# A change to a kernel

A Trainium2 kernel in raw Bass. Each change is traced through the code before it is run; then its result is given, and at the end why.

## The inputs

From the reference program:

~~~python
kernel_name = 'mk_adaln_d1_jaxref_r8_7c14a1'
~~~

The reference program's inputs, by name, type and shape:

~~~text
L0_attn_x: float32 [8, 512, 128]
L0_attn_A: float32 [64, 64]
L0_attn_Bw: float32 [64, 128]
L0_attn_Bb: float32 [64]
L0_attn_Cw: float32 [128, 64]
L0_attn_Cb: float32 [128]
L0_attn_Dw: float32 [128, 128]
L0_attn_Db: float32 [128]
L0_attn_W_ih: float32 [384, 128]
L0_attn_b_ih: float32 [384]
L0_attn_W_hh: float32 [384, 128]
L0_attn_b_hh: float32 [384]
L0_attn_proj_w: float32 [128, 128]
L0_attn_proj_b: float32 [128]
L0_attn_gate_w: float32 [2, 128]
L0_attn_gate_b: float32 [2]
L0_ffn_gate_w: float32 [8, 128]
L0_ffn_w1: float32 [8, 128, 512]
L0_ffn_b1: float32 [8, 512]
L0_ffn_w2: float32 [8, 512, 128]
L0_ffn_b2: float32 [8, 128]
L0_c: float32 [8, 128]
L0_wmod: float32 [128, 768]
~~~

## The kernel

This version passes the check below. Parts that the changes do not touch are left out, as marked.

~~~python
import concourse.bass as bass
from concourse import mybir
from contextlib import ExitStack
F32 = mybir.dt.float32
BF16 = mybir.dt.bfloat16
I32 = mybir.dt.int32
U32 = mybir.dt.uint32
ALU = mybir.AluOpType
ACT = mybir.ActivationFunctionType
AX = mybir.AxisListType
P = 128
B = 8
T = 16
NT = 32
SSM = 64
E = 8
FC = 4
EPS = 1e-5
BANK = 512
R_WIDE, N_WIDE, Z_WIDE, S_WIDE = 16, 32, 48, 128
HW = 64
KB = 3
W_HH, W_IH, W_B, W_DG = 0, 3 * P, 6 * P, 7 * P
W_PROJ = W_DG + P + 2
W_ROUTE = W_PROJ + P
W_MOD = W_ROUTE + E
W_ALL = W_MOD + 6 * P
BI_ALL = 2 * P + 2
CB_N, CB_IH, CB_HH = 0, 2, 5
CB_ALL = 8
C_ID, C_SCORE = 0, P
C_ALL = C_SCORE + E
Y_S, Y_G, Y_R = 0, P, P + 2
SEED_STEPS = 6
BIAS_STEPS = 9
SIZE = [6, 6, 6, 6, 5, 3]
NG = len(SIZE)
FIRST = [sum(SIZE[:k]) for k in range(NG)]
GMAX = max(SIZE)
SMAX = GMAX + E - 1
SLOT0 = [sum(SIZE[:k]) + k * (E - 1) for k in range(NG + 1)]
NSLOT = SLOT0[NG]
DISPATCH_STEPS = 10
PLACE_STEPS = 5
BLOCKS = -(-(E * GMAX + E - 1) // FC) * FC
NBUF = 4
RING = 12
W_EXP = 2 * FC * P + FC + P
BUSY_EARLY = (3, 4, 5, 6, 7, 9, 10, 14, 15)
BUSY_LATE = (1, 2, 3, 4, 5, 6, 7, 8, 9, 10, 14, 15)
LATE = 26
def group_of_tile(j):
    return max(k for k in range(NG) if FIRST[k] <= j)
def group_of_slot(n):
    return max(k for k in range(NG) if SLOT0[k] <= n)
def last_tile(k):
    return FIRST[k] + SIZE[k] - 1
def place_at(j, n):
    if n < 2:
        return (j + 2) * T - 1
    return (j + 2) * T + (n - 2 if j + 2 < NT else 0)
def dispatch_at(k, n):
    at = (last_tile(k) + 2) * T
    return at + (2 + n if at < NT * T else 1 + n // 3)
def scatter_at(j):
    return (j + 2) * T + (4 if j + 2 < NT else 0)
def rows_at(k):
    return dispatch_at(k, DISPATCH_STEPS - 1) + 1
# ... lines 69 to 81 left out
        for what in todo:
# ... lines 83 to 95 left out
PAIR_AT, X_AT, Y_AT = schedule()
Y_STEP = {n: u for u, n in Y_AT.items()}
# ... lines 98 to 111 left out
GATHER_AT, FINAL_AT = final_steps()
U_END = max(FINAL_AT.values()) + 4
def adaln_kernel(nc, x, silu_in, weights, ssm_weights, w1, b1, w2, b2, col_bias, bias_a, bias_b,
                 bias_const, const, out):
    ctx = ExitStack()
    with ctx:
        def sb(name, shape, dt=F32):
            return ctx.enter_context(nc.sbuf_tensor(name, shape, dt))
        def bank(name):
            return ctx.enter_context(nc.psum_tensor(name, [P, 512], F32))
        def sem(name):
            return ctx.enter_context(nc.semaphore(name))
        x_sb = sb("x_sb", [P, NT * P])
        w_sb = sb("w_sb", [P, W_ALL])
        ws_sb = sb("ws_sb", [P, 2 * P])
        w_all = sb("w_all", [P, E, W_EXP])
        wx = sb("wx", [P, NBUF, W_EXP])
        wx1, wx2 = wx[:, :, 0:FC * P], wx[:, :, FC * P:2 * FC * P]
        bx1, bx2 = wx[:, :, 2 * FC * P:2 * FC * P + FC], wx[:, :, 2 * FC * P + FC:W_EXP]
        cb_sb = sb("cb_sb", [P, CB_ALL])
        gate_bias = sb("gate_bias", [P, 3])
        r_seed = sb("r_seed", [P, P])
        n_seed = sb("n_seed", [P, 2 * P])
        zs_seed = sb("zs_seed", [P, 2 * P])
        const_sb = sb("const_sb", [P, C_ALL])
        ba_sb = sb("ba_sb", [KB, BI_ALL])
        bb_sb = sb("bb_sb", [KB, BI_ALL])
        bc_sb = sb("bc_sb", [KB, KB])
        part_f = sb("part_f", [KB, BI_ALL])
        part_b = sb("part_b", [KB, BI_ALL], BF16)
# ... lines 142 to 150 left out
        zeros = sb("zeros", [P, BANK])
# ... lines 152 to 166 left out
        h1T = sb("h1T", [P, 2, P])
# ... lines 168 to 188 left out
        before = sb("before", [P, P], BF16)
# ... lines 190 to 210 left out
        xs_sb = sb("xs_sb", [P, NBUF, P])
        xT = sb("xT", [P, 2, P])
        hid_a = sb("hid_a", [P, 2, P])
        hid_b = sb("hid_b", [P, 2, P])
        y_sb = sb("y_sb", [P, NBUF, P])
        yg = sb("yg", [P, 4, P])
        fin_g = sb("fin_g", [P, P])
        o_sb = sb("o_sb", [P, 2, P])
        nr_bank = [bank("nr_bank0"), bank("nr_bank1")]
        zs_bank = bank("zs_bank")
        hid_bank = [bank("hid_bank_a"), bank("hid_bank_b")]
        y_bank, x_bank = bank("y_bank"), bank("x_bank")
        work = bank("work")
        rows = [nc.dram_tensor(f"rows{g}", (BLOCKS * P, P), F32) for g in range(3)]
        c_loaded, s_loaded, m_loaded = sem("c_loaded"), sem("s_loaded"), sem("m_loaded")
        x0_loaded, w_loaded, x_loaded = sem("x0_loaded"), sem("w_loaded"), sem("x_loaded")
        bias_loaded = sem("bias_loaded")
        bias_step, ones_set, ws_cleared = sem("bias_step"), sem("ones_set"), sem("ws_cleared")
        ct_sig_done, ct_done, ct_ready = sem("ct_sig_done"), sem("ct_done"), sem("ct_ready")
        mod_filled, mod_copied, mod_step, mod_ready = (
            sem("mod_filled"), sem("mod_copied"), sem("mod_step"), sem("mod_ready"))
        s_ready, bank_filled, w_all_loaded = sem("s_ready"), sem("bank_filled"), sem("w_all_loaded")
        state_zeroed, zeros_set, ring_cleared = sem("state_zeroed"), sem("zeros_set"), sem("ring_cleared")
        h_hist_ready, s_hist_ready = sem("h_hist_ready"), sem("s_hist_ready")
        r_ready, z_ready, rn_ready, s_fac_ready = sem("r_ready"), sem("z_ready"), sem("rn_ready"), sem("s_fac_ready")
        sig_ready = sem("sig_ready")
        r_seeded, n_seeded, zs_seeded, seed_step = sem("r_seeded"), sem("n_seeded"), sem("zs_seeded"), sem("seed_step")
        pre_n_ready, hs_ready, tanh_ready, h_ready = (
            sem("pre_n_ready"), sem("hs_ready"), sem("tanh_ready"), sem("h_ready"))
        ve1_done, ve2_done, rs1_ready, rs2_ready = sem("ve1_done"), sem("ve2_done"), sem("rs1_ready"), sem("rs2_ready")
        ln1_step, h1_ready = sem("ln1_step"), sem("h1_ready")
        h1T_filled, h1T_ready = sem("h1T_filled"), sem("h1T_ready")
        y_filled, gates_ready, yr_ready, mix_ready = (
# ... lines 244 to 252 left out
        scattered, xs_loaded = [sem(f"scattered{g}") for g in range(3)], [sem(f"xs_loaded{b}") for b in range(NBUF)]
        wx_loaded = [sem(f"wx_loaded{b}") for b in range(NBUF)]
        y_stored = [sem(f"y_stored{b}") for b in range(NBUF)]
        yg_loaded = [sem(f"yg_loaded{b}") for b in range(4)]
        x_filled, xT_ready = sem("x_filled"), sem("xT_ready")
        w1a_ready, w1b_ready, relu_a_ready, relu_b_ready = (
            sem("w1a_ready"), sem("w1b_ready"), sem("relu_a_ready"), sem("relu_b_ready"))
        w2_done, y_ready, fin_step, o_ready, stored = (
            sem("w2_done"), sem("y_ready"), sem("fin_step"), sem("o_ready"),
            [sem("stored0"), sem("stored1")])
        def ge(eng, s, n):
            if n > 0:
                eng.wait_ge(s, n)
        def exists(tile):
            return 0 <= tile < NT
        def steps(step):
            for u in range(U_END):
                step(u, u // T, u // T % 2, u % T)
        def below(n, b, m):
            return len(range(b, n, m)) if n > b else 0
        def r_cols(q, t, width=B):
            return nr_bank[1 - q][:, 2 * P + t * B:2 * P + t * B + width]
        def n_pairs(q, t, width=B):
            return nr_bank[q][:, 2 * t * B:2 * (t * B + width)].rearrange("p (b k) -> p b k", k=2)
        def h_of(q, t, width=B):
            return h_ring[:, q, t, 0:3 * width].rearrange("p (b m) -> p b m", m=3)[:, :, 2]
        def z_cols(g, width=B):
            at = 2 * P + g % (2 * T) * B
            return zs_bank[:, at:min(at + width, 4 * P)]
        def s_cols(g, rows=P, width=B):
            at = g % (2 * T) * B
            return zs_bank[0:rows, at:at + width]
        def zs_tile(c):
            at = c % 2 * P
            return zs_bank[:, :].rearrange("p (g n) -> p g n", g=2)[:, :, at:at + P]
        mod_sa, mod_ca, mod_ga, mod_sb, mod_cb, mod_gb = (mod[:, k * P:(k + 1) * P] for k in range(6))
        ident = const_sb[:, C_ID:C_ID + P]
        ones_tok = ones_bf[0:KB, :]
        block = ctx.enter_context(nc.Block())
        @block.sync
        def _(eng):
# ... lines 294 to 296 left out
            eng.dma_start(const_sb[:, :], const[:, :]).then_inc(s_loaded, 16)
            eng.dma_start(w_sb[:, 0:W_MOD], weights[:, 0:W_MOD]).then_inc(w_loaded, 16)
            eng.wait_ge(ws_cleared, 1)
            eng.dma_start(ws_sb[0:SSM, 0:SSM], ssm_weights[:, 0:SSM]).then_inc(w_loaded, 16)
# ... lines 301 to 305 left out
            for part, at, n in ((w1, 0, FC * P), (w2, FC * P, FC * P), (b1, 2 * FC * P, FC), (b2, 2 * FC * P + FC, P)):
                eng.dma_start(w_all[:, :, at:at + n],
                              part[:, :].rearrange("p (e n) -> p e n", e=E)).then_inc(w_all_loaded, 16)
            eng.wait_ge(zeros_set, 1)
            def zero_rows(g):
                eng.dma_start(rows[g].ap().rearrange("(p s r) d -> p s (r d)", p=P, r=FC),
                              zeros[:, :].unsqueeze(1).to_broadcast([P, BLOCKS // FC, BANK])
                              ).then_inc(rows_zeroed[g], 16)
            def blocks(k):
                return rows[k % 3].ap().rearrange("(s p) d -> p s d", p=P)
            zero_rows(0)
            def load_expert(n):
# ... lines 318 to 323 left out
                e = eng.value_load(expert[0:1, k, s:s + 1], min_val=0, max_val=E - 1)
                eng.dma_start(wx[:, b:b + 1, :], w_all[:, bass.ds(e, 1), :]).then_inc(wx_loaded[b], 16)
                if s == 0:
                    eng.wait_ge(scattered[k % 3], 16 * sum(SIZE[i] for i in range(k % 3, k + 1, 3)))
                at = eng.value_load(place[0:1, k, s:s + 1], min_val=0, max_val=BLOCKS - 1)
                eng.dma_start(xs_sb[:, b:b + 1, :], blocks(k)[:, bass.ds(at, 1), :]).then_inc(xs_loaded[b], 16)
            def store_y(n):
                k, b = group_of_slot(n), n % NBUF
                s = n - SLOT0[k]
                ge(eng, y_ready, n + 1)
                at = eng.value_load(place[0:1, k, s:s + 1], min_val=0, max_val=BLOCKS - 1)
                eng.dma_start(blocks(k)[:, bass.ds(at, 1), :], y_sb[:, b:b + 1, :]).then_inc(y_stored[b], 16)
            load_at = {}
            for n in range(NSLOT):
# ... lines 338 to 342 left out
            def step(u, c, q, t):
                if t == 0 and c in (2, 6):
                    ge(eng, h_ready, u)
                    zero_rows(1 if c == 2 else 2)
                for n in load_at.get(u, []):
                    load_expert(n)
                if u - 1 in Y_AT:
                    store_y(Y_AT[u - 1])
                for j in range(NT):
                    if u == FINAL_AT[j] + 3:
                        ge(eng, o_ready, j + 1)
                        eng.dma_start(out[:, j * P:(j + 1) * P], o_sb[:, j % 2, :]).then_inc(stored[j % 2], 16)
# ... lines 355 to 358 left out
        def _(eng):
            eng.memset(zeros[:, :], 0.0).then_inc(zeros_set, 1)
            eng.memset(ws_sb[:, :], 0.0).then_inc(ws_cleared, 1)
            eng.memset(half[:, :], -0.5).then_inc(zeros_set, 1)
            eng.memset(eps[:, :], EPS).then_inc(zeros_set, 1)
            eng.memset(nhn[:, :, :, :], 0.0).then_inc(state_zeroed, 1)
            eng.memset(r_fac[:, :, :, 0], 0.0).then_inc(state_zeroed, 1)
            eng.memset(z_fac[:, :, :, 0], 0.0).then_inc(state_zeroed, 1)
            eng.memset(z_fac[:, :, :, 1], -1.0).then_inc(state_zeroed, 1)
            eng.memset(s_ring[:, 1, T - 1, :], 0.0).then_inc(state_zeroed, 1)
            eng.memset(s_ring[:, 0, :, :], 0.0).then_inc(state_zeroed, 1)
            nc.gpsimd.iota(order_i[:, :], [[1, P]], base=0, channel_multiplier=-1).then_inc(iota_set, 1)
            nc.gpsimd.iota(count_i[:, :], [[1, 16]], base=0, channel_multiplier=0).then_inc(iota_set, 1)
            nc.gpsimd.iota(block_i[:, :], [[P, E * GMAX]], base=0, channel_multiplier=0).then_inc(iota_set, 1)
            eng.wait_ge(zeros_set, 3)
            def rstd(j, mv, ve, rs, step, ve_done, ready):
                ge(eng, step, 3 * j + 2)
                ge(eng, ready, j)
                nc.gpsimd.tensor_tensor(ve[:, :], mv[:, 1:2], eps[:, :], ALU.add).then_inc(ve_done, 1)
                ge(eng, ve_done, j + 1)
                nc.gpsimd.tensor_tensor(rs[:, :], ve[:, :], half[:, :], ALU.pow).then_inc(ready, 1)
            def index(tensor, j):
                return bass.IndirectOffsetOnAxis(ap=tensor[:, j:j + 1], axis=0)
            def scatter(j):
                k = group_of_tile(j)
                if j == FIRST[k]:
                    eng.wait_ge(rows_zeroed[k % 3], 16)
                    if k >= 3:
                        for b in range(4):
                            ge(eng, yg_loaded[b], 16 * below(FIRST[k - 2], b, 4))
                eng.wait_ge(placed, PLACE_STEPS * (j + 1))
                nc.gpsimd.indirect_dma_start(rows[k % 3].ap(), index(pos, j),
                                             h2_ring[:, j % RING, :], None).then_inc(scattered[k % 3], 16)
            def gather(j):
                k = group_of_tile(j)
                for b in range(NBUF):
                    ge(eng, y_stored[b], 16 * below(SLOT0[k + 1], b, NBUF))
                ge(eng, o_ready, j - 3)
                nc.gpsimd.indirect_dma_start(yg[:, j % 4, :], None,
                                             rows[k % 3].ap(), index(pos, j)).then_inc(yg_loaded[j % 4], 16)
            rstd(0, mv1, ve1, rs1, ln1_step, ve1_done, rs1_ready)
            def step(u, c, q, t):
                if t == 0 and exists(c + 1):
                    rstd(c + 1, mv1, ve1, rs1, ln1_step, ve1_done, rs1_ready)
                if t == 6 and exists(c - 1):
                    rstd(c - 1, mv2, ve2, rs2, ln2_step, ve2_done, rs2_ready)
                for j in range(NT):
                    if u == scatter_at(j):
                        ge(eng, h_ready, min(u, NT * T))
                        scatter(j)
                    if u == GATHER_AT[j]:
                        ge(eng, h_ready, min(u, NT * T))
                        gather(j)
            steps(step)
        @block.scalar
        def _(eng):
            eng.dma_start(w_sb[:, W_MOD:], weights[:, W_MOD:]).then_inc(m_loaded, 16)
            eng.wait_ge(zeros_set, 1)
            def clear(ring, first, end, width):
                nc.scalar.copy(ring[:, 1, first:end, :], zeros[:, 0:width].unsqueeze(1).to_broadcast(
                    [P, end - first, width])).then_inc(ring_cleared, 1)
            clear(h_ring, 0, 8, 3 * HW)
            eng.wait_ge(c_loaded, 16)
# ... lines 422 to 424 left out
            for k in range(2):
# ... lines 426 to 428 left out
                nc.scalar.copy(mod[:, k * 3 * P:(k + 1) * 3 * P],
                               nr_bank[k][:, 0:3 * P]).then_inc(mod_copied, 1)
            def pre_transposed(j, q):
                ge(eng, h1T_filled, j + 1)
                nc.scalar.copy(h1T[:, q, :], work[:, 0:P]).then_inc(h1T_ready, 1)
            def seed_r(q):
                nc.scalar.copy(r_cols(q, 0, P), r_seed[:, :]).then_inc(r_seeded, 1)
            def seed_zs(q):
                nc.scalar.copy(zs_tile(q), zs_seed[:, :].rearrange("p (g n) -> p g n", g=2)).then_inc(zs_seeded, 1)
            def exponentials(j):
                ge(eng, ld_ready, j + 1)
                ge(eng, onehot_ready, j)
                nc.scalar.activation(sp[:, :], ld[:, :], ACT.Sigmoid).then_inc(sp_ready, 1)
                nc.scalar.activation(sn[:, :], ld[:, :], ACT.Sigmoid, scale=-1.0).then_inc(sp_ready, 1)
            def step(g, c, q, t):
                if 0 < g <= NT * T:
                    ge(eng, s_ready, g)
                    nc.scalar.activation(s_fac[0:SSM, 0, :], s_cols(g - 1, SSM), ACT.Copy)
                    nc.scalar.activation(s_fac[0:SSM, 1, :], s_cols(g - 1, SSM), ACT.Sigmoid).then_inc(s_fac_ready, 1)
                if exists(c):
                    ge(eng, r_ready, g + 1)
                    nc.scalar.activation(r_fac[:, t % 2, :, 1], r_cols(q, t),
                                         ACT.Sigmoid).then_inc(rn_ready, 1)
                    if t == 12 and exists(c - 1):
                        exponentials(c - 1)
                    ge(eng, z_ready, g + 1)
                    nc.scalar.activation(z_fac[:, t % 2, :, 2], z_cols(g), ACT.Sigmoid).then_inc(sig_ready, 1)
                    ge(eng, pre_n_ready, g + 1)
                    nc.scalar.activation(nhn[:, t % 2, :, 0:3:2],
                                         n_pairs(q, t)[:, :, 1:2].to_broadcast([P, B, 2]),
                                         ACT.Tanh).then_inc(tanh_ready, 1)
                    if t == 3 and exists(c + 1):
                        seed_r(1 - q)
                    if t == 5 and exists(c + 1):
                        ge(eng, hs_ready, g)
                        seed_zs(1 - q)
                elif t == 12 and exists(c - 1):
                    exponentials(c - 1)
                if exists(c - 1) and t == 0:
                    ge(eng, h_ready, c * T)
                    nc.scalar.copy(h_hist[:, :].rearrange("p (t b) -> p t b", b=B),
                                   h_ring[:, 1 - q, :, 0:3 * B].rearrange("p t (b m) -> p t b m", m=3)[:, :, :, 2]
                                   ).then_inc(h_hist_ready, 1)
                if exists(c - 1) and t == 1:
                    ge(eng, hs_ready, c * T)
                    nc.scalar.copy(s_hist[:, :].rearrange("p (t b) -> p t b", b=B),
                                   s_ring[:, 1 - q, :, 0:B]).then_inc(s_hist_ready, 1)
                if g in X_AT:
                    n = X_AT[g]
                    ge(eng, x_filled, n + 1)
                    nc.scalar.copy(xT[:, n % 2, :], x_bank[:, 0:P]).then_inc(xT_ready, 1)
                if PAIR_AT.get(g, " ")[0] in "AC":
                    kind, n = PAIR_AT[g]
                    h = kind == "C"
                    ge(eng, w1a_ready, 2 * n + h + 1)
                    nc.scalar.activation(hid_a[:, h, :], hid_bank[0][:, 0:P], ACT.Relu,
                                         bias=bx1[:, n % NBUF, 2 * h:2 * h + 1]).then_inc(relu_a_ready, 1)
                if exists(c + 1):
                    if t == 7:
                        pre_transposed(c + 1, 1 - q)
                j = c - 1
                if exists(j):
                    if t == 3:
                        ge(eng, y_filled, j + 1)
                        nc.scalar.activation(g_sb[:, :], work[:, Y_G:Y_G + 2], ACT.Sigmoid).then_inc(gates_ready, 1)
                        ge(eng, gates_ready, j + 1)
                        nc.scalar.activation(yr_sb[:, :], work[:, Y_R:Y_R + P], ACT.Copy,
                                             scale=g_sb[:, 1:2]).then_inc(yr_ready, 1)
                    if t == 9:
                        ge(eng, h2T_filled, j + 1)
                        nc.scalar.copy(h2T[:, 1 - q, :], work[:, 0:P]).then_inc(h2T_ready, 1)
            eng.wait_ge(seed_step, SEED_STEPS)
            eng.wait_ge(mod_copied, 2)
            seed_r(0)
            eng.wait_ge(bank_filled, 1)
            seed_zs(0)
            pre_transposed(0, 0)
            steps(step)
        @block.vector
        def _(eng):
            nc.vector.memset(h_ring[:, 1, T - 1, :], 0.0).then_inc(state_zeroed, 1)
            nc.vector.memset(h_ring[:, 0, :, :], 0.0).then_inc(state_zeroed, 1)
# ... lines 511 to 513 left out
            nc.vector.tensor_copy(ct_tok[:, :].rearrange("p (t b) -> p t b", b=B),
                                  ct_sig[:, :].unsqueeze(1).to_broadcast([P, T, B])).then_inc(ct_ready, 1)
            def layer_norm(j, st, mv, rs, xc, scale, shift, out, step, rs_ready, ready, part):
                xs = x_sb[:, j * P:(j + 1) * P]
                if part == 0:
# ... lines 519 to 526 left out
                if part == 3:
                    ge(eng, step, 3 * j + 3)
                    ge(eng, rs_ready, j + 1)
                    nc.vector.scalar_tensor_tensor(out=out, in0=xc[:, :], scalar=rs[:, 0:1], in1=shift,
                                                   op0=ALU.mult, op1=ALU.add).then_inc(ready, 1)
            def pre(j, part):
                if part == 3:
                    ge(eng, h1T_filled, j)
                layer_norm(j, st1, mv1, rs1, xc1, mod_ca, mod_sa, h1[:, :], ln1_step, rs1_ready, h1_ready, part)
            def post(j, part):
                if part == 3 and j >= RING:
                    k = group_of_tile(j - RING)
                    ge(eng, scattered[k % 3], 16 * sum(SIZE[i] for i in range(k % 3, k + 1, 3)))
                layer_norm(j, st2, mv2, rs2, xc2, mod_cb, mod_sb, h2_ring[:, j % RING, :], ln2_step, rs2_ready, h2_ready,
                           part)
# ... lines 542 to 545 left out
            eng.wait_ge(zeros_set, 1)
            nc.vector.tensor_tensor(gate_bias[:, :], cb_sb[:, CB_IH:CB_IH + 3], cb_sb[:, CB_HH:CB_HH + 3],
                                    ALU.add).then_inc(seed_step, 1)
            eng.wait_ge(seed_step, 1)
            nc.vector.tensor_scalar(r_seed[:, :], zeros[:, 0:P], gate_bias[:, 0:1], None, ALU.add).then_inc(seed_step, 1)
            seed_n = n_seed[:, :].rearrange("p (c k) -> p c k", k=2)
            for g in range(2):
                nc.vector.tensor_scalar(zs_seed[:, g * P:(g + 1) * P], zeros[:, 0:P], gate_bias[:, 2 - g:3 - g], None,
                                        ALU.add).then_inc(seed_step, 1)
                nc.vector.tensor_scalar(seed_n[:, :, g], zeros[:, 0:P], cb_sb[:, CB_N + g:CB_N + g + 1], None,
                                        ALU.add).then_inc(seed_step, 1)
            eng.wait_ge(seed_step, SEED_STEPS)
            eng.wait_ge(mod_copied, 1)
            nc.vector.tensor_scalar(mod_ca, mod_ca, 1.0, None, ALU.add).then_inc(mod_step, 1)
            eng.wait_ge(mod_step, 1)
            for part in range(2, 4):
                pre(0, part)
            def seed_n_part(q, part):
                half = slice(part * P, (part + 1) * P)
                nc.vector.tensor_copy(nr_bank[q][:, half], n_seed[:, half]).then_inc(n_seeded, 1)
            seed_n_part(0, 0)
            seed_n_part(0, 1)
# ... lines 568 to 570 left out
            ms = mod_s[:, :].rearrange("p (s n) -> p s n", n=P)
            nc.vector.tensor_scalar(mod_cb, mod_cb, 1.0, None, ALU.add).then_inc(mod_step, 1)
            nc.vector.tensor_scalar(ms, gates, 0.0, 2.0, ALU.is_ge, ALU.mult).then_inc(mod_step, 1)
            nc.vector.scalar_tensor_tensor(out=ma, in0=gates, scalar=-1.0, in1=gates,
                                           op0=ALU.mult, op1=ALU.max).then_inc(mod_step, 1)
            eng.wait_ge(mod_step, 4)
            nc.vector.tensor_scalar(ma, ma, 0.25, None, ALU.max).then_inc(mod_step, 1)
            eng.wait_ge(mod_step, 5)
            nc.vector.scalar_tensor_tensor(out=gates, in0=ms, scalar=-1.0, in1=ma,
# ... lines 580 to 583 left out
            def bias_part(n):
# ... lines 585 to 593 left out
                if what == 1 and k == 0:
                    nc.vector.tensor_scalar(bias_bf[:, :], part_b[:, :], mask, None, ALU.mult).then_inc(bias_step, 1)
                if what == 1 and k > 0:
                    nc.vector.scalar_tensor_tensor(out=bias_bf[:, :], in0=part_b[:, :], scalar=mask,
# ... lines 598 to 625 left out
            def route_sum(j):
                ge(eng, route_step, 5 * j + 4)
                nc.vector.reduce_sum(esum[:, :], ex[:, :], AX.X).then_inc(route_step, 1)
            def tables(n):
                if n == 0:
                    eng.wait_ge(iota_set, 3)
                    nc.vector.tensor_scalar(before[:, :], order_i[:, :], 0.0, None, ALU.is_gt).then_inc(tables_set, 1)
                if n == 1:
                    nc.vector.tensor_copy(count[:, :], count_i[:, :]).then_inc(tables_set, 1)
                    nc.vector.tensor_copy(block_row[:, :, :].rearrange("p e i -> p (e i)"),
                                          block_i[:, :]).then_inc(tables_set, 1)
                if n == 2:
                    eng.wait_ge(tables_set, 4)
# ... lines 639 to 656 left out
            def lay_out(k, n):
# ... lines 658 to 686 left out
                if n == 9:
                    nc.vector.tensor_scalar(expert[:, k, 0:s], expert_f[:, 0:s], float(E - 1), None,
                                            ALU.min).then_inc(dispatch, 1)
            def step(g, c, q, t):
                if g == 0:
# ... lines 692 to 702 left out
                if 0 < g <= NT * T:
                    ge(eng, s_fac_ready, g)
                    nc.vector.tensor_tensor(s_ring[0:SSM, pq, pt, 0:B], s_fac[0:SSM, 0, :], s_fac[0:SSM, 1, :],
                                            ALU.mult).then_inc(hs_ready, 1)
                if exists(c):
                    if t in (1, 2) and exists(c + 1):
# ... lines 709 to 713 left out
                if g in Y_AT:
# ... lines 715 to 717 left out
                    nc.vector.tensor_tensor(y_sb[:, n % NBUF, :], y_bank[:, 0:P], bx2[:, n % NBUF, :],
                                            ALU.add).then_inc(y_ready, 1)
                if exists(c):
                    ge(eng, tanh_ready, g + 1)
# ... lines 722 to 731 left out
                if PAIR_AT.get(g, " ")[0] in "AC":
# ... lines 733 to 735 left out
                    nc.vector.tensor_scalar(hid_b[:, h, :], hid_bank[1][:, 0:P],
                                            bx1[:, n % NBUF, 2 * h + 1:2 * h + 2], 0.0,
                                            ALU.add, ALU.max).then_inc(relu_b_ready, 1)
                for i in range(NT):
                    for n in range(PLACE_STEPS):
# ... lines 741 to 780 left out
                                                ALU.add).then_inc(o_ready, 1)
            steps(step)
        @block.tensor
        def _(eng):
            mm = nc.tensor.matmul
            eng.wait_ge(zeros_set, 1)
            for filled in (nr_bank[0], nr_bank[1], zs_bank):
                last = mm(filled[:, :], zeros[:, 0:P], zeros[:, :], start=True, stop=True)
            last.then_inc(bank_filled, 1)
            eng.wait_ge(ct_ready, 1)
            eng.wait_ge(m_loaded, 16)
            for k in range(2):
                mm(nr_bank[k][:, 0:3 * P], ct_tok[:, :], w_sb[:, W_MOD + k * 3 * P:W_MOD + (k + 1) * 3 * P],
                   start=False, stop=True, skip_group_check=True).then_inc(mod_filled, 1)
            for _ in range(2):
                mm(x_bank[:, :], zeros[:, 0:P], zeros[:, :], start=True, stop=True)
            def pre(j, q, part):
                if part == 0:
                    ge(eng, h1_ready, j + 1)
                    nc.tensor.transpose(work[:, 0:P], h1[:, :], ident).then_inc(h1T_filled, 1)
                if part == 1:
                    ge(eng, n_seeded, 2 * j + 2)
                    ge(eng, h1T_ready, j + 1)
                    mm(n_pairs(q, 0, P)[:, :, 1], w_sb[:, W_IH + 2 * P:W_IH + 3 * P], h1T[:, q, :],
                       start=False, stop=True, skip_group_check=True)
                if part == 2:
                    ge(eng, r_seeded, j + 1)
                    mm(r_cols(q, 0, P), w_sb[:, W_IH:W_IH + P], h1T[:, q, :],
                       start=False, stop=True, skip_group_check=True)
                if part in (3, 4):
                    g = part - 3
                    w = (W_B, W_IH + P)[g]
                    ge(eng, zs_seeded, j + 1)
                    mm(zs_tile(q)[:, g, :], w_sb[:, w:w + P], h1T[:, q, :], start=False, stop=True,
                       skip_group_check=True)
            eng.wait_ge(s_loaded, 32)
            pre(0, 0, 0)
            eng.wait_ge(w_loaded, 48)
            for part in range(1, 5):
                pre(0, 0, part)
            eng.wait_ge(state_zeroed, 8)
            def state_space(g, pq, pt):
                return mm(s_cols(g, width=S_WIDE), ws_sb[:, 0:P], s_ring[:, pq, pt, :],
                          start=False, stop=True, skip_group_check=True)
            def hold_clock(u, width):
                ge(eng, xT_ready, sum(at < u for at in X_AT))
                mm(x_bank[:, 0:width], ident, w_sb[:, W_MOD:W_MOD + width], start=True, stop=True)
            def experts(u):
                if u in X_AT:
                    n = X_AT[u]
                    eng.wait_ge(xs_loaded[n % NBUF], 16 * (n // NBUF + 1))
                    ge(eng, xT_ready, n)
                    nc.tensor.transpose(x_bank[:, 0:P], xs_sb[:, n % NBUF, :],
                                        ident).then_inc(x_filled, 1)
                if u in PAIR_AT:
                    kind, n = PAIR_AT[u]
                    b = n % NBUF
                    if kind in "AC":
                        h = kind == "C"
                        if not h:
                            eng.wait_ge(wx_loaded[b], 16 * (n // NBUF + 1))
                            ge(eng, xT_ready, n + 1)
                        at = 2 * h * P
                        ge(eng, relu_a_ready, 2 * n + h)
                        mm(hid_bank[0][:, 0:P], wx1[:, b, at:at + P], xT[:, n % 2, :],
                           start=True, stop=True).then_inc(w1a_ready, 1)
                        ge(eng, relu_b_ready, 2 * n + h)
                        mm(hid_bank[1][:, 0:P], wx1[:, b, at + P:at + 2 * P], xT[:, n % 2, :],
                           start=True, stop=True).then_inc(w1b_ready, 1)
                    else:
                        h = kind == "B"
                        at = 2 * h * P
                        if not h:
                            ge(eng, y_ready, n)
                        ge(eng, relu_a_ready, 2 * n + h + 1)
                        mm(y_bank[:, 0:P], hid_a[:, h, :], wx2[:, b, at:at + P], start=not h, stop=False)
                        ge(eng, relu_b_ready, 2 * n + h + 1)
                        mm(y_bank[:, 0:P], hid_b[:, h, :], wx2[:, b, at + P:at + 2 * P],
                           start=False, stop=h).then_inc(w2_done, 1)
            def step(g, c, q, t):
                if g == T:
                    eng.wait_ge(bias_step, BIAS_STEPS)
                    eng.wait_ge(ones_set, 1)
                    eng.wait_ge(ring_cleared, 4)
                pq, pt = (q, t - 1) if t else (1 - q, T - 1)
                if exists(c):
                    ge(eng, h_ready, g)
                    h = h_of(pq, pt, HW)
                    mm(r_cols(q, t, R_WIDE), w_sb[:, W_HH:W_HH + P], h[:, 0:R_WIDE],
                       start=False, stop=True, skip_group_check=True).then_inc(r_ready, 1)
                    if t == 4 and exists(c + 1):
                        ge(eng, r_seeded, c + 2)
                    mm(n_pairs(q, t, N_WIDE)[:, :, 0], w_sb[:, W_HH + 2 * P:W_HH + 3 * P], h[:, 0:N_WIDE],
                       start=False, stop=True, skip_group_check=True).then_inc(rn_ready, 1)
                    ge(eng, s_fac_ready, g)
                    z = z_cols(g, Z_WIDE)
                    mm(z, w_sb[:, W_HH + P:W_HH + 2 * P], h[:, 0:z.shape[1]],
                       start=False, stop=True, skip_group_check=True).then_inc(z_ready, 1)
                    if g not in PAIR_AT:
                        hold_clock(g, P if c > 0 and t in (0, 1, 2, 9, 10, 11, 12, 13) else 2 * P)
                j = c - 1
                if exists(j):
                    jq = 1 - q
                    if t == 0:
                        ge(eng, ld_ready, j)
                        ge(eng, placed, PLACE_STEPS * (j - 1) + 2)
# ... lines 887 to 893 left out
                    if t == 2:
                        ge(eng, s_hist_ready, c)
                        mm(work[:, Y_S:Y_S + P], s_hist[:, :], ws_sb[:, P:2 * P],
                           start=False, stop=True).then_inc(y_filled, 1)
                    if t == 9:
                        ge(eng, h2_ready, j + 1)
                        if exists(c + 1):
                            ge(eng, h1T_ready, c + 2)
                        nc.tensor.transpose(work[:, 0:P], h2_ring[:, j % RING, :], ident).then_inc(h2T_filled, 1)
                    if t == 10:
                        ge(eng, h2T_ready, j + 1)
                        mm(work[:, 0:E], h2T[:, jq, :], w_sb[:, W_ROUTE:W_ROUTE + E],
                           start=True, stop=True).then_inc(logits_filled, 1)
                if exists(c + 1):
                    if t == 7:
                        ge(eng, mix_ready, c)
                        pre(c + 1, 1 - q, 0)
                experts(g)
                if exists(c - 1) and t == 14:
                    j = c - 1
                    ge(eng, onehot_ready, c)
                    if c == 1:
                        eng.wait_ge(tables_set, 4)
                    mm(work[:, 0:E], before[:, :], onehot[:, j, :], start=True, stop=True, skip_group_check=True)
                    mm(work[:, E:2 * E], ones_bf[:, :], onehot[:, j, :],
                       start=False, stop=True, skip_group_check=True).then_inc(rank_filled, 1)
                if exists(c + 1) and t == 8:
                    ge(eng, rn_ready, 2 * g + 2)
                    pre(c + 1, 1 - q, 1)
                if exists(c):
                    if t == 5 and exists(c + 1):
                        ge(eng, zs_seeded, c + 2)
                    ge(eng, hs_ready, g)
                    ge(eng, sig_ready, g + 1)
                    if exists(c + 1) and t in (12, 13):
                        pre(c + 1, 1 - q, t - 9)
                    state_space(g, pq, pt).then_inc(s_ready, 1)
                if exists(c + 1) and t == 11:
                    ge(eng, tanh_ready, g + 1)
                    pre(c + 1, 1 - q, 2)
            steps(step)
def kernel(**inputs):
    import numpy as np
    import concourse.bacc as bacc
    from concourse.bass_utils import run_bass_kernel_spmd
    a = {k.removeprefix("L0_"): np.asarray(v) for k, v in inputs.items()}
    f32 = np.float32
    def zeros(*shape):
        return np.zeros(shape, f32)
    x = a["attn_x"].reshape(B, NT, T, P).transpose(2, 0, 1, 3).reshape(P, NT * P)
    bw = zeros(P, P)
    bw[:, 0:SSM] = a["attn_Bw"].T
    weights = np.concatenate([a["attn_W_hh"].T, a["attn_W_ih"].T, bw, a["attn_Dw"].T, a["attn_gate_w"].T,
                              a["attn_proj_w"].T, a["ffn_gate_w"].T, a["wmod"]], axis=1)
    ssm_weights = np.concatenate([a["attn_A"].T, a["attn_Cw"].T], axis=1)
    w1 = a["ffn_w1"].transpose(1, 0, 2).reshape(P, E * FC * P)
    w2 = a["ffn_w2"].reshape(E, FC, P, P).transpose(2, 0, 1, 3).reshape(P, E * FC * P)
    b1 = a["ffn_b1"].reshape(E * FC, P).T
    bb = zeros(P)
    bb[0:SSM] = a["attn_Bb"]
    b_ih, b_hh = a["attn_b_ih"].reshape(3, P), a["attn_b_hh"].reshape(3, P)
    col_bias = np.stack([b_hh[2], b_ih[2], b_ih[0], b_ih[1], bb, b_hh[0], b_hh[1], zeros(P)], axis=1)
    def rows(*parts):
        return np.tile(np.concatenate(parts), (KB, 1))
    bias_a = rows(a["attn_Cb"], a["attn_gate_b"], a["attn_proj_b"])
    bias_b = rows(a["attn_Db"], zeros(2), zeros(P))
    part_mask = np.eye(KB, dtype=f32)
    const = zeros(P, C_ALL)
    const[:, C_ID:C_ID + P] = np.eye(P, dtype=f32)
    const[:, C_SCORE:C_SCORE + E] = np.arange(E, 0, -1, dtype=f32)
    arrays = dict(x=x, silu_in=a["c"].T, weights=weights, ssm_weights=ssm_weights, w1=w1, b1=b1, w2=w2, b2=np.tile(a["ffn_b2"].reshape(-1), (P, 1)),
                  col_bias=col_bias, bias_a=bias_a, bias_b=bias_b, bias_const=part_mask, const=const)
    nc = bacc.Bacc("TRN2", target_bir_lowering=False, num_devices=1)
    feeds, args = {}, []
    for name, array in arrays.items():
        array = np.ascontiguousarray(array)
        feeds[f"in_{name}"] = array
        args.append(nc.dram_tensor(f"in_{name}", array.shape, mybir.dt.from_np(array.dtype),
                                   kind="ExternalInput").ap())
    args.append(nc.dram_tensor("out_0", (P, NT * P), F32, kind="ExternalOutput").ap())
    adaln_kernel(nc, *args)
    r = run_bass_kernel_spmd(nc, [feeds], core_ids=[0])
    o = np.asarray(r.results[0]["out_0"]).reshape(T, B, NT, P)
    return np.ascontiguousarray(o.transpose(1, 2, 0, 3).reshape(B, NT * T, P))
~~~

## The check

Each version is built for the chip and then run in the instruction-level simulator with its race detector on. The run must end, and the outputs must be finite and agree with the reference within bounds. A version can fail by a data race, a semaphore race, a deadlock, NaN or inf, wrong values, a read of memory that it has not written, or a refusal by the build. The simulator fills memory that was never written with NaN and refuses most reads of bytes that still belong to an earlier tile. The race detector takes semaphore waits and drains, with what follows from them, as order. Queue order serves between TensorE's matmuls and transposes, except in the row-tile case below; on another engine it does not order a compute instruction's write after an earlier compute instruction's read, whatever the distance. It also counts as data races, when nothing orders them, two engines on one PSUM bank and 32-partition quadrant, reads included; two matmuls from different row tiles of one tiling mode into one bank and quadrant; and two Pool instructions in which different Q7 cores both read or both write the same 16 partitions, the cores being counted from each operand's start partition. A wait on an engine's compute instruction covers its earlier compute instructions. Most reads of SBUF or PSUM bytes last written under another tensor's name are refused, padding included.

## Change 1, to the kernel above

~~~diff
--- before.py
+++ after.py
@@ -17,7 +17,7 @@
 FC = 4
 EPS = 1e-5
 BANK = 512
-R_WIDE, N_WIDE, Z_WIDE, S_WIDE = 16, 32, 48, 128
+R_WIDE, N_WIDE, Z_WIDE, S_WIDE = 16, 32, 32, 128
 HW = 64
 KB = 3
 W_HH, W_IH, W_B, W_DG = 0, 3 * P, 6 * P, 7 * P
@@ -132,7 +132,7 @@
         gate_bias = sb("gate_bias", [P, 3])
         r_seed = sb("r_seed", [P, P])
         n_seed = sb("n_seed", [P, 2 * P])
-        zs_seed = sb("zs_seed", [P, 2 * P])
+        z_seed, s_seed = sb("z_seed", [P, P]), sb("s_seed", [P, P])
         const_sb = sb("const_sb", [P, C_ALL])
         ba_sb = sb("ba_sb", [KB, BI_ALL])
         bb_sb = sb("bb_sb", [KB, BI_ALL])
@@ -217,9 +217,9 @@
         fin_g = sb("fin_g", [P, P])
         o_sb = sb("o_sb", [P, 2, P])
         nr_bank = [bank("nr_bank0"), bank("nr_bank1")]
-        zs_bank = bank("zs_bank")
+        z_bank, s_bank = bank("z_bank"), bank("s_bank")
         hid_bank = [bank("hid_bank_a"), bank("hid_bank_b")]
-        y_bank, x_bank = bank("y_bank"), bank("x_bank")
+        y_bank = bank("y_bank")
         work = bank("work")
         rows = [nc.dram_tensor(f"rows{g}", (BLOCKS * P, P), F32) for g in range(3)]
         c_loaded, s_loaded, m_loaded = sem("c_loaded"), sem("s_loaded"), sem("m_loaded")
@@ -234,7 +234,8 @@
         h_hist_ready, s_hist_ready = sem("h_hist_ready"), sem("s_hist_ready")
         r_ready, z_ready, rn_ready, s_fac_ready = sem("r_ready"), sem("z_ready"), sem("rn_ready"), sem("s_fac_ready")
         sig_ready = sem("sig_ready")
-        r_seeded, n_seeded, zs_seeded, seed_step = sem("r_seeded"), sem("n_seeded"), sem("zs_seeded"), sem("seed_step")
+        r_seeded, n_seeded, z_seeded, s_seeded, seed_step = (
+            sem("r_seeded"), sem("n_seeded"), sem("z_seeded"), sem("s_seeded"), sem("seed_step"))
         pre_n_ready, hs_ready, tanh_ready, h_ready = (
             sem("pre_n_ready"), sem("hs_ready"), sem("tanh_ready"), sem("h_ready"))
         ve1_done, ve2_done, rs1_ready, rs2_ready = sem("ve1_done"), sem("ve2_done"), sem("rs1_ready"), sem("rs2_ready")
@@ -277,14 +278,11 @@
         def h_of(q, t, width=B):
             return h_ring[:, q, t, 0:3 * width].rearrange("p (b m) -> p b m", m=3)[:, :, 2]
         def z_cols(g, width=B):
-            at = 2 * P + g % (2 * T) * B
-            return zs_bank[:, at:min(at + width, 4 * P)]
+            at = g % (2 * T) * B
+            return z_bank[:, at:at + width]
         def s_cols(g, rows=P, width=B):
             at = g % (2 * T) * B
-            return zs_bank[0:rows, at:at + width]
-        def zs_tile(c):
-            at = c % 2 * P
-            return zs_bank[:, :].rearrange("p (g n) -> p g n", g=2)[:, :, at:at + P]
+            return s_bank[0:rows, at:at + width]
         mod_sa, mod_ca, mod_ga, mod_sb, mod_cb, mod_gb = (mod[:, k * P:(k + 1) * P] for k in range(6))
         ident = const_sb[:, C_ID:C_ID + P]
         ones_tok = ones_bf[0:KB, :]
@@ -433,8 +431,10 @@
                 nc.scalar.copy(h1T[:, q, :], work[:, 0:P]).then_inc(h1T_ready, 1)
             def seed_r(q):
                 nc.scalar.copy(r_cols(q, 0, P), r_seed[:, :]).then_inc(r_seeded, 1)
-            def seed_zs(q):
-                nc.scalar.copy(zs_tile(q), zs_seed[:, :].rearrange("p (g n) -> p g n", g=2)).then_inc(zs_seeded, 1)
+            def seed_z(q):
+                nc.scalar.copy(z_bank[:, q * P:(q + 1) * P], z_seed[:, :]).then_inc(z_seeded, 1)
+            def seed_s(q):
+                nc.scalar.copy(s_bank[:, q * P:(q + 1) * P], s_seed[:, :]).then_inc(s_seeded, 1)
             def exponentials(j):
                 ge(eng, ld_ready, j + 1)
                 ge(eng, onehot_ready, j)
@@ -449,6 +449,8 @@
                     ge(eng, r_ready, g + 1)
                     nc.scalar.activation(r_fac[:, t % 2, :, 1], r_cols(q, t),
                                          ACT.Sigmoid).then_inc(rn_ready, 1)
+                    if t == 5 and exists(c + 1):
+                        seed_s(1 - q)
                     if t == 12 and exists(c - 1):
                         exponentials(c - 1)
                     ge(eng, z_ready, g + 1)
@@ -460,8 +462,7 @@
                     if t == 3 and exists(c + 1):
                         seed_r(1 - q)
                     if t == 5 and exists(c + 1):
-                        ge(eng, hs_ready, g)
-                        seed_zs(1 - q)
+                        seed_z(1 - q)
                 elif t == 12 and exists(c - 1):
                     exponentials(c - 1)
                 if exists(c - 1) and t == 0:
@@ -476,7 +477,7 @@
                 if g in X_AT:
                     n = X_AT[g]
                     ge(eng, x_filled, n + 1)
-                    nc.scalar.copy(xT[:, n % 2, :], x_bank[:, 0:P]).then_inc(xT_ready, 1)
+                    nc.scalar.copy(xT[:, n % 2, :], hid_bank[0][:, P:2 * P]).then_inc(xT_ready, 1)
                 if PAIR_AT.get(g, " ")[0] in "AC":
                     kind, n = PAIR_AT[g]
                     h = kind == "C"
@@ -501,7 +502,8 @@
             eng.wait_ge(mod_copied, 2)
             seed_r(0)
             eng.wait_ge(bank_filled, 1)
-            seed_zs(0)
+            seed_z(0)
+            seed_s(0)
             pre_transposed(0, 0)
             steps(step)
         @block.vector
@@ -550,7 +552,7 @@
             nc.vector.tensor_scalar(r_seed[:, :], zeros[:, 0:P], gate_bias[:, 0:1], None, ALU.add).then_inc(seed_step, 1)
             seed_n = n_seed[:, :].rearrange("p (c k) -> p c k", k=2)
             for g in range(2):
-                nc.vector.tensor_scalar(zs_seed[:, g * P:(g + 1) * P], zeros[:, 0:P], gate_bias[:, 2 - g:3 - g], None,
+                nc.vector.tensor_scalar((z_seed, s_seed)[g][:, :], zeros[:, 0:P], gate_bias[:, 1 + g:2 + g], None,
                                         ALU.add).then_inc(seed_step, 1)
                 nc.vector.tensor_scalar(seed_n[:, :, g], zeros[:, 0:P], cb_sb[:, CB_N + g:CB_N + g + 1], None,
                                         ALU.add).then_inc(seed_step, 1)
@@ -784,7 +786,7 @@
         def _(eng):
             mm = nc.tensor.matmul
             eng.wait_ge(zeros_set, 1)
-            for filled in (nr_bank[0], nr_bank[1], zs_bank):
+            for filled in (nr_bank[0], nr_bank[1], z_bank, s_bank):
                 last = mm(filled[:, :], zeros[:, 0:P], zeros[:, :], start=True, stop=True)
             last.then_inc(bank_filled, 1)
             eng.wait_ge(ct_ready, 1)
@@ -793,7 +795,7 @@
                 mm(nr_bank[k][:, 0:3 * P], ct_tok[:, :], w_sb[:, W_MOD + k * 3 * P:W_MOD + (k + 1) * 3 * P],
                    start=False, stop=True, skip_group_check=True).then_inc(mod_filled, 1)
             for _ in range(2):
-                mm(x_bank[:, :], zeros[:, 0:P], zeros[:, :], start=True, stop=True)
+                mm(hid_bank[1][:, :], zeros[:, 0:P], zeros[:, :], start=True, stop=True)
             def pre(j, q, part):
                 if part == 0:
                     ge(eng, h1_ready, j + 1)
@@ -807,12 +809,14 @@
                     ge(eng, r_seeded, j + 1)
                     mm(r_cols(q, 0, P), w_sb[:, W_IH:W_IH + P], h1T[:, q, :],
                        start=False, stop=True, skip_group_check=True)
-                if part in (3, 4):
-                    g = part - 3
-                    w = (W_B, W_IH + P)[g]
-                    ge(eng, zs_seeded, j + 1)
-                    mm(zs_tile(q)[:, g, :], w_sb[:, w:w + P], h1T[:, q, :], start=False, stop=True,
-                       skip_group_check=True)
+                if part == 3:
+                    ge(eng, z_seeded, j + 1)
+                    mm(z_bank[:, q * P:(q + 1) * P], w_sb[:, W_IH + P:W_IH + 2 * P], h1T[:, q, :],
+                       start=False, stop=True, skip_group_check=True)
+                if part == 4:
+                    ge(eng, s_seeded, j + 1)
+                    mm(s_bank[:, q * P:(q + 1) * P], w_sb[:, W_B:W_B + P], h1T[:, q, :],
+                       start=False, stop=True, skip_group_check=True)
             eng.wait_ge(s_loaded, 32)
             pre(0, 0, 0)
             eng.wait_ge(w_loaded, 48)
@@ -823,40 +827,31 @@
                 return mm(s_cols(g, width=S_WIDE), ws_sb[:, 0:P], s_ring[:, pq, pt, :],
                           start=False, stop=True, skip_group_check=True)
             def hold_clock(u, width):
-                ge(eng, xT_ready, sum(at < u for at in X_AT))
-                mm(x_bank[:, 0:width], ident, w_sb[:, W_MOD:W_MOD + width], start=True, stop=True)
-            def experts(u):
-                if u in X_AT:
-                    n = X_AT[u]
-                    eng.wait_ge(xs_loaded[n % NBUF], 16 * (n // NBUF + 1))
-                    ge(eng, xT_ready, n)
-                    nc.tensor.transpose(x_bank[:, 0:P], xs_sb[:, n % NBUF, :],
-                                        ident).then_inc(x_filled, 1)
-                if u in PAIR_AT:
-                    kind, n = PAIR_AT[u]
-                    b = n % NBUF
-                    if kind in "AC":
-                        h = kind == "C"
-                        if not h:
-                            eng.wait_ge(wx_loaded[b], 16 * (n // NBUF + 1))
-                            ge(eng, xT_ready, n + 1)
-                        at = 2 * h * P
-                        ge(eng, relu_a_ready, 2 * n + h)
-                        mm(hid_bank[0][:, 0:P], wx1[:, b, at:at + P], xT[:, n % 2, :],
-                           start=True, stop=True).then_inc(w1a_ready, 1)
-                        ge(eng, relu_b_ready, 2 * n + h)
-                        mm(hid_bank[1][:, 0:P], wx1[:, b, at + P:at + 2 * P], xT[:, n % 2, :],
-                           start=True, stop=True).then_inc(w1b_ready, 1)
-                    else:
-                        h = kind == "B"
-                        at = 2 * h * P
-                        if not h:
-                            ge(eng, y_ready, n)
-                        ge(eng, relu_a_ready, 2 * n + h + 1)
-                        mm(y_bank[:, 0:P], hid_a[:, h, :], wx2[:, b, at:at + P], start=not h, stop=False)
-                        ge(eng, relu_b_ready, 2 * n + h + 1)
-                        mm(y_bank[:, 0:P], hid_b[:, h, :], wx2[:, b, at + P:at + 2 * P],
-                           start=False, stop=h).then_inc(w2_done, 1)
+                ge(eng, relu_b_ready, sum(at < u and what[0] in "AC" for at, what in PAIR_AT.items()))
+                mm(hid_bank[1][:, 0:width], ident, w_sb[:, W_MOD:W_MOD + width], start=True, stop=True)
+            def slot_rows(n):
+                eng.wait_ge(xs_loaded[n % NBUF], 16 * (n // NBUF + 1))
+                ge(eng, relu_a_ready, 2 * n)
+                nc.tensor.transpose(hid_bank[0][:, P:2 * P], xs_sb[:, n % NBUF, :], ident).then_inc(x_filled, 1)
+            def expert_half(u, second):
+                kind, n = PAIR_AT[u]
+                b, h = n % NBUF, kind in "CB"
+                at = (2 * h + second) * P
+                if kind in "AC":
+                    if kind == "A" and not second:
+                        eng.wait_ge(wx_loaded[b], 16 * (n // NBUF + 1))
+                        ge(eng, xT_ready, n + 1)
+                    ge(eng, (relu_a_ready, relu_b_ready)[second], 2 * n + h)
+                    mm(hid_bank[second][:, 0:P], wx1[:, b, at:at + P], xT[:, n % 2, :],
+                       start=True, stop=True).then_inc((w1a_ready, w1b_ready)[second], 1)
+                    return
+                if kind == "D" and not second:
+                    ge(eng, y_ready, n)
+                ge(eng, (relu_a_ready, relu_b_ready)[second], 2 * n + h + 1)
+                last = mm(y_bank[:, 0:P], (hid_a, hid_b)[second][:, h, :], wx2[:, b, at:at + P],
+                          start=kind == "D" and not second, stop=kind == "B" and second)
+                if second:
+                    last.then_inc(w2_done, 1)
             def step(g, c, q, t):
                 if g == T:
                     eng.wait_ge(bias_step, BIAS_STEPS)
@@ -872,12 +867,11 @@
                         ge(eng, r_seeded, c + 2)
                     mm(n_pairs(q, t, N_WIDE)[:, :, 0], w_sb[:, W_HH + 2 * P:W_HH + 3 * P], h[:, 0:N_WIDE],
                        start=False, stop=True, skip_group_check=True).then_inc(rn_ready, 1)
-                    ge(eng, s_fac_ready, g)
+                    if t == 6 and exists(c + 1):
+                        ge(eng, z_seeded, c + 2)
                     z = z_cols(g, Z_WIDE)
                     mm(z, w_sb[:, W_HH + P:W_HH + 2 * P], h[:, 0:z.shape[1]],
                        start=False, stop=True, skip_group_check=True).then_inc(z_ready, 1)
-                    if g not in PAIR_AT:
-                        hold_clock(g, P if c > 0 and t in (0, 1, 2, 9, 10, 11, 12, 13) else 2 * P)
                 j = c - 1
                 if exists(j):
                     jq = 1 - q
@@ -908,7 +902,22 @@
                     if t == 7:
                         ge(eng, mix_ready, c)
                         pre(c + 1, 1 - q, 0)
-                experts(g)
+                if g in X_AT:
+                    slot_rows(X_AT[g])
+                if g in PAIR_AT:
+                    expert_half(g, False)
+                elif exists(c):
+                    hold_clock(g, P if c > 0 and t in (0, 1, 2, 9, 10, 11, 12, 13) else 2 * P)
+                if exists(c):
+                    if t == 5 and exists(c + 1):
+                        ge(eng, s_seeded, c + 2)
+                    ge(eng, hs_ready, g)
+                    ge(eng, s_fac_ready, g)
+                    if t == 13 and exists(c + 1):
+                        pre(c + 1, 1 - q, 4)
+                    state_space(g, pq, pt).then_inc(s_ready, 1)
+                if g in PAIR_AT:
+                    expert_half(g, True)
                 if exists(c - 1) and t == 14:
                     j = c - 1
                     ge(eng, onehot_ready, c)
@@ -917,20 +926,15 @@
                     mm(work[:, 0:E], before[:, :], onehot[:, j, :], start=True, stop=True, skip_group_check=True)
                     mm(work[:, E:2 * E], ones_bf[:, :], onehot[:, j, :],
                        start=False, stop=True, skip_group_check=True).then_inc(rank_filled, 1)
-                if exists(c + 1) and t == 8:
-                    ge(eng, rn_ready, 2 * g + 2)
-                    pre(c + 1, 1 - q, 1)
-                if exists(c):
-                    if t == 5 and exists(c + 1):
-                        ge(eng, zs_seeded, c + 2)
-                    ge(eng, hs_ready, g)
-                    ge(eng, sig_ready, g + 1)
-                    if exists(c + 1) and t in (12, 13):
-                        pre(c + 1, 1 - q, t - 9)
-                    state_space(g, pq, pt).then_inc(s_ready, 1)
-                if exists(c + 1) and t == 11:
-                    ge(eng, tanh_ready, g + 1)
-                    pre(c + 1, 1 - q, 2)
+                if exists(c + 1):
+                    if t == 8:
+                        ge(eng, rn_ready, 2 * g + 2)
+                    if t == 11:
+                        ge(eng, tanh_ready, g + 1)
+                    if t == 12:
+                        ge(eng, sig_ready, g + 1)
+                    if t in (8, 11, 12):
+                        pre(c + 1, 1 - q, max(t - 9, 1))
             steps(step)
 def kernel(**inputs):
     import numpy as np
~~~

### Trace

1. The hunks in order.
- `Z_WIDE` goes from 48 to 32.
- `zs_seed` becomes `z_seed` and `s_seed`, each [P, P].
- Banks `zs_bank` and `x_bank` go; `z_bank` and `s_bank` come.
- Semaphore `zs_seeded` becomes `z_seeded` and `s_seeded`.
- `z_cols` and `s_cols` each start at column 0 of their own bank.
- ScalarE: `seed_s` follows the r sigmoid at t=5 and `seed_z` follows the tanh. The `hs_ready` wait before the seed goes. The xT copy reads `hid_bank[0][:, P:2 * P]`.
- VectorE: the seeds take biases 1 and 2.
- TensorE: prefill of four banks, clock matmuls into `hid_bank[1]`, `pre` parts 3 and 4 split, `experts` cut into `slot_rows` and `expert_half`.
- TensorE step: the s matmul moves between the two expert halves, and several waits move.

2. Space. PSUM held nr0, nr1, zs, hid a, hid b, y, x, work: 8. It now holds nr0, nr1, z, s, hid a, hid b, y, work: 8. SBUF seeds total 2·P columns as before. One more semaphore is added.

3. Seeds. `gate_bias` column 1 is CB_IH+1 plus CB_HH+1, the z bias; column 2 is the Bb column plus zeros. g=0 writes `z_seed` from `1:2`, g=1 writes `s_seed` from `2:3`. The old code put `2-g` in halves ordered s, z, so the values agree. Increments: 1+1+2·2 = 6 = `SEED_STEPS`. ScalarE waits for 6 before its first seed.

4. Column ranges. g%32=0: z columns 0:32. g%32=13: 104:136, spilling into tile 1. g%32=31: 248:280, inside 512. s with width 128: 248:376. The full-bank `start=True` matmuls of zeros write all 512 columns of both banks, so the bits are set everywhere. The Trainium skill's PSUM page says ScalarE writes leave the bits alone and a matmul without `first_mm` adds where they are set. Each seed is therefore accumulated upon. The spill adds products of columns beyond B: the h ring and `s_ring` are cleared at start and written only in the real columns by the printed lines, so zeros are added.

5. Start-up. The inc `bank_filled` hangs on the s_bank fill, the last of four, so it covers z_bank too. ScalarE waits for it, then `seed_z(0)`, `seed_s(0)`. TensorE parts 3 and 4 wait `z_seeded` 1 and `s_seeded` 1. Ordered.

6. s_bank in steady state, g=21 (c=1, t=5). ScalarE waits `s_ready` 21, which is state_space(20); reads `s_cols(20)`; increments `s_fac_ready` to 21; then `seed_s(0)`. TensorE reaches the s matmul only after `ge(eng, s_seeded, c + 2)` = 3 and `s_fac_ready` 21. Is the seed, a write on ScalarE, ordered after ScalarE's own earlier reads of tile 0? The last was `s_cols(15)` at g=16, raising `s_fac_ready` to 16. state_space(16) waited for that and raised `s_ready` to 17, and ScalarE waited for 17 at g=17. Closed by that chain.

7. Was the dropped `sig_ready` wait before state_space needed? It kept TensorE off the shared bank while ScalarE read z. The banks differ now. `s_fac_ready` at g covers both s readers, Copy and Sigmoid. `pre(…, 4)` at t=13 comes after the same waits. ScalarE's next s read waits `s_ready` g+1, whose increment follows both matmuls.

8. z_bank. z matmul(g) must follow ScalarE's z sigmoid of g-1. TensorE waits `h_ready` g; VectorE raised it after `tanh_ready` g; the tanh follows the sigmoid on ScalarE, and a wait covers earlier instructions. `seed_z` at t=5 follows `z_ready` g+1, so z matmul(g) has ended. The next z matmul at t=6 waits `z_seeded` c+2. Old reads of that tile precede through h_ready and r_ready. Part 3 at t=12 ends the step after `sig_ready` g+1, and ScalarE next reads z after `z_ready` g+2, which comes behind part 3 in the queue. The dropped `s_fac_ready` wait before z guarded only the shared bank. The dropped `hs_ready` wait in the seed guarded no z_bank access in the printed lines.

9. Parts at t=8, 11, 12: `max(t - 9, 1)` gives 1, 2, 3. Part 1 keeps `rn_ready` 2g+2 and part 2 keeps `tanh_ready`. Part 1 is now issued after state_space, still after its wait. Part 0 stays at t=7, and h1T is waited for by part 1.

10. hid_bank[0]: can the transpose into P:2P meet ScalarE reading 0:P? `slot_rows(n)` waits `relu_a_ready` 2n, so both relus of slots 0..n-1 are done. Can an expert matmul meet the xT copy? Kind A of slot n waits `xT_ready` n+1, and the C matmul of n follows A. A C matmul of n-1 cannot follow X of n, since that wait demanded its relu. The next slot's transpose waits for 2n+2, which also comes after the copy of n. A `start=True` matmul clears bits but not the data of P:2P, and nothing accumulates there.

11. Could that wait deadlock? It needs X_AT[n] to lie in a step after C of slot n-1. For n=0 the wait is absent. For n=1 it needs 2, from A and C of slot 0. If X(1) fell in the step of C(0), `slot_rows` would stand before `expert_half` and block. The lines of `schedule` that fix this are left out, so this remains open.

12. hid_bank[1]. `hold_clock` waits for every relu_b of an A or C step before u, so VectorE is not reading. For a pair at g-1, its second half was issued in step g-1 before this wait, and VectorE reaches relu_b without needing TensorE's step g in the printed lines. Next A or C uses `start=True`, so clock data are overwritten. The two opening fills precede all readers. The clock is held only for steps outside PAIR_AT, as before.

13. Expert halves. A: at=0 then P; C: 2P then 3P; D: 0, P; B: 2P, 3P, as before. In y_bank, start holds only for the first half of D; stop for the second half of B; `w2_done` is raised once per D and B, as before. The s matmul between halves is in another bank, so its group does not matter. D's first half waits `y_ready` n.

14. Does the later second half block VectorE? If a y read in VectorE's step g waited on it, TensorE would still need only `hs_ready` g, already issued earlier in that VectorE step, and `s_fac_ready` g from ScalarE's step top. At t=5 `s_seeded` needs only ScalarE past `r_ready`. At t=6 `z_seeded` came from step t=5. No cycle.

15. Tail. At c=NT-1 no seed is issued and no seeded wait is made. At g=512 ScalarE waits `s_ready` 512, supplied by g=511. Later steps run `slot_rows` and both halves with no `exists(c)` work; `hold_clock` is skipped by `elif exists(c)`.

16. Weighing. No fault follows from the printed lines. The riskiest new access is the x transpose into hid_bank[0] beside the relu reads; `ge(eng, relu_a_ready, 2 * n)` closes it as a race. The remaining doubt is a deadlock should the unseen schedule put X(n) at or before C(n-1). The forecast is a pass.

Verdict before the run: it passes the check (chance of passing: 82 in 100).

### Result

The version passed the check.

## Why change 1 passed

A near version failed with a data race:

~~~text
PsumBankConflict: PSUM bank conflict (core 0): Activation READ(s_bank) and the earlier PE WRITE(s_bank) both use PSUM bank 3, partitions 0-31, and nothing orders them: the earlier instruction is PE instruction #88 and engine Activation is only synchronized with PE instructions through #87.
Prior Instruction I-16996 :  PE Matmult wait:S[s_seeded]>=2 out=[dt.float32@s_bank_set+128:[[512, 128], [1, 128]]] in=[dt.float32@h1T_set+128:[[256, 128], [1, 128]], dt.float32@w_sb_set+768:[[1930, 128], [1, 128]]] start_tensor_calc=False stop_tensor_calc=True tile_size=(128, 128) tile_position=(0, 0) 
[cut]
~~~

From that version to this one:

~~~diff
--- before.py
+++ after.py
@@ -914,4 +914,6 @@
                     ge(eng, hs_ready, g)
                     ge(eng, s_fac_ready, g)
+                    if t == 13 and exists(c + 1):
+                        pre(c + 1, 1 - q, 4)
                     state_space(g, pq, pt).then_inc(s_ready, 1)
                 if g in PAIR_AT:
@@ -932,5 +934,5 @@
                     if t == 12:
                         ge(eng, sig_ready, g + 1)
-                    if t in (8, 11, 12, 13):
+                    if t in (8, 11, 12):
                         pre(c + 1, 1 - q, max(t - 9, 1))
             steps(step)
~~~

The place that broke in the near version is the part-4 matmul at t=13, which writes a tile of `s_bank` and, unless ordered, can do so while ScalarE reads other columns of that bank. At the next step ScalarE waits `ge(eng, s_ready, g)` and reads `s_cols(g - 1, SSM)`. That wait covers only PE work up to the instruction carrying the increment, `state_space(g, pq, pt).then_inc(s_ready, 1)`. This version issues `pre(c + 1, 1 - q, 4)` just before it, so the increment covers both matmuls.

The near version had 13 in `if t in (8, 11, 12, 13):`, and part 4 came after the increment. Its message fits: the prior write waits `s_seeded` >= 2 and writes `s_bank` from column 128, which is part 4 for tile 1 at c=0. It is PE #88, and Activation was synchronized only through #87, likely the s matmul. Different columns do not help: the check, and the PSUM page of the Trainium skill, count a conflict by bank and 32-partition quadrant.

In the other direction, the waits `s_fac_ready` g and `hs_ready` g stand before part 4, so ScalarE's earlier s reads are done. Part 3 may stay after the s matmul: it writes `z_bank`, waits `sig_ready` g+1, and stands in the queue before the next `z_ready`. The near run shows the checker's report; no chip run is shown.

The trace in hindsight. The forecast was right. Step 7 decided it: "ScalarE's next s read waits `s_ready` g+1, whose increment follows both matmuls" is the order the near version lacked. The last step ranked the x transpose in `hid_bank[0]` as riskiest, while the near run shows part 4 in `s_bank` was a place that had broken. Step 11 left a deadlock open, should X(n) stand at or before C(n-1) in the unseen `schedule`; the pass settles that for this schedule. Step 4's claim that the spill adds only zeros rests partly on left-out ring clears and h writes, and steps 8, 12 and 14 rest partly on left-out VectorE lines; the pass agrees with them.

To carry over. When matmuls into one PSUM bank are reordered around the one whose increment releases another engine's read of that bank, check that every write which can be in flight stands before that increment or behind a wait for the read, even if the columns differ.
